# A change to a kernel

A Trainium2 kernel in Tile for eight cores. Each change is traced through the code before it is run; then its result is given, and at the end why.

## The inputs

From the reference program:

~~~python
kernel_name = 'mk_adaln_ffn_d1_seqx_r4_f74301'
_drawn_inputs = setup_float32
def setup_float32(seed: int=0):
    np.random.seed(seed)
    _w = jnp.asarray
    def _rec_inputs():
        import jax
        import jax.numpy as jnp
        _rk = jax.random.key(0)
        x = -1.394e-06 + 0.9999 * jax.random.normal(jax.random.fold_in(_rk, 1), (16, 256, 512), jnp.float32)
        _lenS = 256 - jax.random.randint(jax.random.fold_in(_rk, 7), (16,), 0, max(1, 256 // 4) + 1, jnp.int32)
        _lenS2 = 256 - jax.random.randint(jax.random.fold_in(_rk, 8), (16,), 0, max(1, 256 // 4) + 1, jnp.int32)
        cond_2048 = -0.00499425 + 1.0058 * jax.random.normal(jax.random.fold_in(_rk, 11), (16, 512), jnp.float32)
        return (x, cond_2048)
    x, cond_2048 = _rec_inputs()
    def _L0_cond_setup():
        import jax, jax.numpy as jnp
        import numpy as np
        B, T, D = (16, 128, 512)
        key = jax.random.key(0)
        k0, k1, k2, k3 = jax.random.split(key, 4)
        scale = 1.0 / np.sqrt(D)
        return {'initial_state': jax.random.normal(k0, (B, D), jnp.float32), 'inputs': jax.random.normal(k1, (B, T, D), jnp.float32), 'W_ih': jax.random.normal(k2, (D, 3 * D), jnp.float32) * scale, 'W_hh': jax.random.normal(k3, (D, 3 * D), jnp.float32) * scale, 'b_ih': jnp.zeros((3 * D,), jnp.float32), 'b_hh': jnp.zeros((3 * D,), jnp.float32)}
    _L0_cond_all = _L0_cond_setup()
    _L0_cond_in = {k: v for k, v in _L0_cond_all.items() if k in ('W_ih', 'W_hh', 'b_ih', 'b_hh')}
    del _L0_cond_all
    def _L0_ffn_setup():
        import jax, jax.numpy as jnp
        import numpy as np
        IN_F, OUT_F = (512, 512)
        N_EXPERTS, RANK, TOP_K = (8, 128, 2)
        key = jax.random.key(0)
        k_x, k_r, k_a, k_b = jax.random.split(key, 4)
        hidden_states = jax.random.normal(k_x, (4, 1024, IN_F), dtype=jnp.float32)
        router_w = jax.random.normal(k_r, (IN_F, N_EXPERTS), dtype=jnp.float32) * IN_F ** (-0.5)
        Wa = jax.random.normal(k_a, (N_EXPERTS, IN_F, RANK), dtype=jnp.float32) * IN_F ** (-0.5)
        Wb = jax.random.normal(k_b, (N_EXPERTS, RANK, OUT_F), dtype=jnp.float32) * RANK ** (-0.5)
        return {'hidden_states': hidden_states, 'router_w': router_w, 'Wa': Wa, 'Wb': Wb}
    _L0_ffn_all = _L0_ffn_setup()
    _L0_ffn_in = {k: v for k, v in _L0_ffn_all.items() if k in ('router_w', 'Wa', 'Wb')}
    del _L0_ffn_all
    return {'x': x, 'cond_2048': cond_2048, 'L0_cond_W_ih': _L0_cond_in['W_ih'], 'L0_cond_W_hh': _L0_cond_in['W_hh'], 'L0_cond_b_ih': _L0_cond_in['b_ih'], 'L0_cond_b_hh': _L0_cond_in['b_hh'], 'L0_ffn_router_w': _L0_ffn_in['router_w'], 'L0_ffn_Wa': _L0_ffn_in['Wa'], 'L0_ffn_Wb': _L0_ffn_in['Wb']}
def setup_float32(seed=0):
    import zlib
    import numpy as np
    out = dict(_drawn_inputs(seed))
    spreads = {'L0_cond_b_ih': (0.0, 0.1), 'L0_cond_b_hh': (0.0, 0.1)}
    factors = {}
    for name, (base, spread) in spreads.items():
        noise = np.random.default_rng([zlib.crc32(name.encode()), seed]).standard_normal(out[name].shape)
        drawn = base * np.exp(spread * noise) if base else spread * noise
        out[name] = jnp.asarray(drawn.astype(out[name].dtype))
    for name, factor in factors.items():
        out[name] = (out[name] * factor).astype(out[name].dtype)
    return out
def setup_inputs():
    return {k: jnp.asarray(v).astype(jnp.bfloat16) for k, v in setup_float32(0).items()}
~~~

## The kernel

This version passes the check below. Parts that the changes do not touch are left out, as marked.

~~~python
from concourse import bass, mybir
from concourse.kernels.custom_comms.mesh import tile_mesh_allgather_device
from concourse.libnrt import PhysicalAddress, get_dma_mask_from_physical
from concourse.masks import make_identity
from concourse.replica_groups import logical_to_physical_core_id
BF = mybir.dt.bfloat16
FP = mybir.dt.float16
F32 = mybir.dt.float32
U32 = mybir.dt.uint32
I32 = mybir.dt.int32
ACT = mybir.ActivationFunctionType
ALU = mybir.AluOpType
ENG = mybir.EngineType
L = 8
SWEEPS = 3
FIRST = 6
TOL = 2.0 ** -8
REDO = 30
STEP_PE = "iZ0 iN0 iN1 iZ1 iR1 iR0 Z00 R10 R00 N00 R01 N01 R11 N11 Z01 N10 Z11 Z10".split()
STEP_ACT = "r0 r1 z0 c0 n0 z1 c1 n1".split()
STEP_DVE = "t0 u0 t1 y0 u1 m0 h0 y1 m1 h1".split()
def input_shard_spec():
    b = ("core_a", "core_b", "hbm")
    return {"x": (b, None, None), "cond_2048": (b, None)}
def place(s):
    if s == 7:
        return 3, 0
    if s == 6:
        return 3, 64
    return s // 2, 64 * (s % 2)
def home(s):
    s = (s + 1) % L
    return s // 2, 64 * (s % 2)
def route_to_rank0(arm):
    me = arm.logical % 8
    phys = logical_to_physical_core_id(arm.logical - me, arm.node_id_4)
    root = PhysicalAddress.from_phys(phys, node_id=arm.node_id_4)
    return me, root, get_dma_mask_from_physical(arm.pa.phys, phys)
HOP = {"PA": .2, "PV": .2, "AV": .152, "VA": .128, "VV": .128, "VP": .149, "AG": .18, "GV": .076, "VG": .15, "AS": .1, "SS": 2.0, "SV": 2.2,
       "PP": 0., "AP": .1, "AA": .15, "GP": .15, "GA": .15, "GG": .1}
class Op:
    def __init__(self, eng, dur, fn, main):
        self.eng, self.dur, self.fn, self.main = eng, dur, fn, main
        self.deps, self.users, self.at, self.rank, self.lift = set(), [], None, 0.0, 0.0
    def ready(self, memo):
        t = memo.get(self)
        if t is None:
            t = 0.0
            for d in self.deps:
                e = (d.at if d.at is not None else d.ready(memo)) + d.dur
                t = max(t, e + HOP.get(d.eng + self.eng, .15))
            memo[self] = t
        return t
class Plan:
    def __init__(self):
        self.ops, self.writer, self.readers = [], {}, {}
    def add(self, eng, dur, fn, r=(), w=(), main=False):
        o = Op(eng, dur, fn, main)
        for k in r:
            if k in self.writer:
                o.deps.add(self.writer[k])
            self.readers.setdefault(k, []).append(o)
        for k in w:
            if k in self.writer:
                o.deps.add(self.writer[k])
            o.deps.update(q for q in self.readers.get(k, ()) if q is not o)
            self.writer[k], self.readers[k] = o, []
        for d in o.deps:
            d.users.append(o)
        o.num = len(self.ops)
        self.ops.append(o)
        return o
    def arrival(self, at, key):
        o = self.add("D", 0.0, None, [], [key])
        o.at = at
    def order(self, queues, slack, free):
        for o in reversed(self.ops):
            o.rank = max((u.rank + HOP.get(o.eng + u.eng, .15) for u in o.users), default=0.) + o.dur
        for o in self.ops:
            o.rank += o.lift
        pos = dict.fromkeys("PAVGS", 0)
        free = dict(free)
        miss = {o: sum(d.at is None for d in o.deps) for o in self.ops}
        open_ = {e: {o for o in self.ops if o.eng == e and not o.main and not miss[o]} for e in "PAVGS"}
        done = []
        total = sum(o.eng != "D" for o in self.ops)
        while len(done) < total:
            best = stuck = None
            memo = {}
            for e in "PAVGS":
                q = queues.get(e, ())
                head = q[pos[e]] if pos[e] < len(q) else None
                ht = max(free[e], head.ready(memo)) if head else None
                fill = None
                for o in open_[e]:
                    t = max(free[e], o.ready(memo))
                    key = (max(t, free[e] + .04), -o.rank, o.num)
                    if fill is None or key < fill[0]:
                        fill = (key, t, o)
                if fill and (head is None or fill[1] + fill[2].dur <= ht + slack):
                    c = (fill[1], e, fill[2])
                elif head is not None and not miss[head]:
                    c = (ht, e, head)
                else:
                    if fill and (stuck is None or fill[1] < stuck[0]):
                        stuck = (fill[1], e, fill[2])
                    continue
                if best is None or c[0] < best[0]:
                    best = c
            t, e, o = best or stuck
            o.at = t
            free[e] = t + o.dur
            if o.main:
                pos[e] += 1
            else:
                open_[e].remove(o)
            for u in o.users:
                miss[u] -= 1
                if not miss[u] and not u.main:
                    open_[u.eng].add(u)
            done.append(o)
        done.sort(key=lambda o: (o.at, o.num))
        return done
def kernel(tc, ins, outs):
    nc = tc.nc
    x, cond = ins["x"], ins["cond_2048"]
    out = outs[0]
    with tc.sbuf_pool(name="w", bufs=1) as wp, tc.psum_pool(name="ps", bufs=1) as ps, \
            tc.tile_pool(name="dr", bufs=1, space=bass.MemoryType.DRAM) as dp:
        BK = [ps.tile([128, 512], F32, name=f"B{i}") for i in range(8)]
        X, Y = BK[6], BK[7]
        zeros = wp.tile([128, 512], BF, name="zeros")
        nc.vector.memset(zeros[:], 0.0)
        bias2 = wp.tile([2, 1536], BF, name="bias2")
        xt = [wp.tile([128, 512], BF, name=f"xt{t}") for t in range(4)]
        xf = [wp.tile([128, 512], BF, name=f"xf{t}") for t in range(4)]
        xr = x[:, :, :].rearrange("b (j s) d -> s j b d", s=L)
        def load_x(t):
            for s in range(L):
                tt, off = place(s)
                if tt == t:
                    nc.sync.dma_start(out=xt[t][off:off + 64, :], in_=xr[s])
        wi = [wp.tile([128, 1536], BF, name=f"wi{k}") for k in range(4)]
        wh = [wp.tile([128, 1536], BF, name=f"wh{k}") for k in range(4)]
        def load_w(dst, name, k):
            nc.sync.dma_start(out=dst[k][:], in_=ins[name][128 * k:128 * k + 128, :])
        small = wp.tile([32, 128], BF, name="small")
        rw = wp.tile([128, 4, 8], BF, name="rw")
        wa = wp.tile([128, 8, 4, 128], BF, name="wa")
        wb = wp.tile([128, 8, 512], BF, name="wb")
        for i, n in enumerate(("L0_cond_b_ih", "L0_cond_b_hh")):
            nc.scalar.dma_start(out=bias2[i:i + 1, :], in_=ins[n][:].rearrange("(o m) -> o m", o=1))
        with tc.manual_schedule(engines={ENG.SP}):
# ... lines 154 to 157 left out
            load_w(wi, "L0_cond_W_ih", 2)
            nc.sync.dma_start(out=small[0:8, :], in_=cond[:, :].rearrange("b (k p) -> (b k) p", p=128))
            for i, n in enumerate(("L0_cond_b_ih", "L0_cond_b_hh")):
                nc.sync.dma_start(out=small[8 + 12 * i:20 + 12 * i, :], in_=ins[n][:].rearrange("(m p) -> m p", p=128))
            load_w(wi, "L0_cond_W_ih", 3)
            load_x(3)
            for k in range(4):
                load_w(wh, "L0_cond_W_hh", k)
            load_x(0)
            nc.sync.dma_start(out=rw[:], in_=ins["L0_ffn_router_w"][:, :].rearrange("(k p) e -> p k e", p=128))
            nc.sync.dma_start(out=wa[:], in_=ins["L0_ffn_Wa"][:, :, :].rearrange("e (k p) r -> p e k r", p=128))
            nc.sync.dma_start(out=wb[:], in_=ins["L0_ffn_Wb"][:, :, :].rearrange("e r d -> r e d"))
            for s in (7, 0, 1, 2, 3, 4, 5, 6):
                t, off = home(s)
                nc.sync.dma_start(out=xf[t][off:off + 64, :], in_=xr[s])
        plan = Plan()
        for key, at in ((("x", 1), 3.9), (("b",), 4.2), (("wi", 0), 5.2), (("wi", 1), 6.4), (("x", 2), 6.9), (("wi", 2), 8.0),
                        (("small",), 8.2), (("wi", 3), 9.3), (("x", 3), 9.7), (("wh", 0), 10.9), (("wh", 1), 12.1),
                        (("wh", 2), 13.3), (("wh", 3), 14.5), (("x", 0), 15.0), (("rw",), 15.3), (("wa",), 21.2), (("wb",), 24.5),
                        (("xf", 0), 26.), (("xf", 1), 27.), (("xf", 2), 28.), (("xf", 3), 29.)):
            plan.arrival(at, key)
        ident = wp.tile([128, 128], BF, name="ident")
        make_identity(nc, ident[:])
        ident16 = wp.tile([128, 128], FP, name="ident16")
        nc.vector.tensor_copy(ident16[:], ident[:])
        ones1 = wp.tile([128, 1], BF, name="ones1")
        nc.vector.memset(ones1[:], 1.0)
        row01 = wp.tile([2, 128], BF, name="row01")
        row0 = wp.tile([2, 128], BF, name="row0")
        nc.vector.memset(row01[:], 1.0)
        nc.vector.memset(row0[:], 0.0)
        nc.vector.memset(row0[0:1, :], 1.0)
        neghalf = wp.tile([128, 1], F32, name="neghalf")
        nc.vector.memset(neghalf[:], -0.5)
        iota = wp.tile([128, 8], F32, name="iota")
        for e in range(8):
            nc.gpsimd.memset(iota[:, e:e + 1], float(e))
        cpad = wp.tile([128, 4, 128], FP, name="cpad")
        nc.gpsimd.memset(cpad[:], 0.0)
        for i in range(10):
            nc.tensor.matmul(X[:], zeros[:, 0:128], zeros[:], start=True, stop=True)
        hist = [wp.tile([128, 4, 130], FP, name=f"hist{t}") for t in range(4)]
        last = wp.tile([128, 4, 64], FP, name="last")
        bcol = wp.tile([128, 24], F32, name="bcol")
        brz = wp.tile([128, 8], F32, name="brz")
        bhc = bcol[:, 20:24]
        bhn = wp.tile([128, 4, 64], BF, name="bhn")
        gi = [[wp.tile([128, 4, 128], FP, name=f"gi{t}_{g}") for g in range(3)] for t in range(4)]
        xT = [wp.tile([128, 4, 128], BF, name=f"xT{t}") for t in range(4)]
        def m4(b):
            return b[:].rearrange("p (m n) -> p m n", m=4)
        def bank_key(b):
            return ("RNZ"[b // 2], b % 2) if b < 6 else ("XY"[b - 6], 0)
        def turn(t, b):
            ptb = BK[b][:].bitcast(BF)
            def pe():
                for k in range(4):
                    nc.tensor.transpose(ptb[:, 128 * k:128 * k + 128], xt[t][:, 128 * k:128 * k + 128], ident[:])
            plan.add("P", .264, pe, [("x", t)], [bank_key(b)])
            plan.add("V", .331, lambda: nc.vector.tensor_copy(xT[t][:].rearrange("p k n -> p (k n)"), ptb[:, 0:512]),
                     [bank_key(b)], [("xT", t)])
        def project_bias(g, b):
            pg = m4(BK[b])
            def pe():
                for m in range(4):
                    nc.tensor.matmul(pg[:, m, :], bias2[:, 512 * g + 128 * m:512 * g + 128 * m + 128],
                                     (row0 if g == 2 else row01)[:], start=(m == 0), stop=False, skip_group_check=True)
            plan.add("P", .264, pe, [("b",)], [bank_key(b)])
        def project(t, g, k, b, first=False):
            pg = m4(BK[b])
            def pe():
# ... lines 229 to 232 left out
        def project_out_bias(t, g, b):
            plan.add("V", .602, lambda: nc.vector.tensor_tensor(
                gi[t][g][:], m4(BK[b]), brz[:, 4 * g:4 * g + 4].unsqueeze(2).to_broadcast([128, 4, 128]), ALU.add),
                [bank_key(b), ("brz",)], [("gi", t, g)])
        def project_out(t, g, b, eng):
            f = nc.scalar.copy if eng == "A" else nc.vector.tensor_copy
            plan.add(eng, .478 if eng == "A" else .6, lambda: f(gi[t][g][:], m4(BK[b])), [bank_key(b)], [("gi", t, g)])
        HS = [slice(0, 2), slice(2, 4)]
        def state(s):
            t, off = home(s)
            off += 2 if t == 0 else 0
            return hist[t][:, :, off:off + 64]
        sc = {}
        def scan_gates(t, banks):
            for nm in ("r", "z", "c", "u", "n", "v"):
                sc[nm, t] = wp.tile([128, 4, 128], FP, name=f"sc{nm}{t}")
            S = lambda nm, h: sc[nm, t][:, HS[h], :]
            P = [m4(BK[b]) for b in banks]
            K = [bank_key(b) for b in banks]
# ... lines 252 to 255 left out
                    plan.add("V", .263, lambda m=m: nc.vector.scalar_tensor_tensor(
                        sc["u", t][:, m, :], sc["r", t][:, m, :], bcol[:, 20 + m:21 + m], P[2][:, m, :], ALU.mult, ALU.add),
                        [k("r"), K[2], ("bhc",)], [k("u") + (m,)])
# ... lines 259 to 263 left out
                plan.add("V", .135, lambda h=h: nc.vector.tensor_scalar(S("c", h), S("z", h), -1.0, 1.0, ALU.mult, ALU.add),
                         [k("z")], [k("c")])
                plan.add("V", .202, lambda h=h: nc.vector.tensor_mul(S("v", h), S("c", h), S("n", h)), [k("c"), k("n")], [k("v")])
        G1, G2, G3 = (0, 1, 2), (3, 4, 5), (6, 7, 0)
        turn(1, 6)
        for G in (G1, G2):
# ... lines 270 to 272 left out
        for t, G in ((1, G1), (2, G2)):
# ... lines 274 to 278 left out
            plan.add("P", .066, lambda: nc.tensor.transpose(pstb[:, 0:32], small[:], ident[0:32, 0:32]), [("small",)], [("X", 0)])
            plan.add("V", .07, lambda: nc.vector.tensor_copy(bcol[:], pstb[:, 8:32]), [("X", 0)], [("bhc",)])
            plan.add("V", .073, lambda: nc.vector.tensor_copy(hist[0][:, :, 0:2], pstb[:, 0:8].rearrange("p (b k) -> p k b", b=2)),
                     [("X", 0)], [("h0",)])
            plan.add("V", .2, lambda: nc.vector.tensor_copy(bhn[:], bhc.unsqueeze(2).to_broadcast([128, 4, 64])), [("bhc",)], [("bhn",)])
            plan.add("V", .07, lambda: nc.vector.tensor_add(brz[:], bcol[:, 0:8], bcol[:, 12:20]), [("bhc",)], [("brz",)])
# ... lines 285 to 290 left out
        for h in range(2):
            cur, ck = sc["v", 1][:, HS[h], 0:64], ("v", 1, h, "sc")
            for s in range(3, FIRST):
                t, off = place(s)
                p = wp.tile([128, 2, 64], FP, name=f"scp{s}{h}")
                k = lambda nm: (nm, t, h, "sc")
                new = state(s)[:, HS[h], :]
                plan.add("V", .135, lambda p=p, cur=cur, t=t, off=off, h=h: nc.vector.tensor_mul(
                    p[:], sc["z", t][:, HS[h], off:off + 64], cur), [k("z"), ck], [("p", s, h)])
                plan.add("V", .135, lambda p=p, new=new, t=t, off=off, h=h: nc.vector.tensor_add(
                    new, p[:], sc["v", t][:, HS[h], off:off + 64]), [k("v"), ("p", s, h)], [("h", s, h)])
# ... lines 302 to 304 left out
        def project_all(t, banks):
            for g, b in zip((2, 1, 0), banks):
                if g == 2:
                    project_bias(g, b)
                for k in range(4):
                    project(t, g, k, b, g < 2 and k == 0)
                if g == 2:
                    project_out(t, g, b, "A")
                else:
                    project_out_bias(t, g, b)
        project_all(3, G3)
        tmp = [{(nm, h): wp.tile([128, 2, 64], FP, name=f"{nm}{h}{i}") for nm in "rzctnuymh" for h in range(2)}
# ... lines 317 to 319 left out
        GI = {"R": 0, "Z": 1, "N": 2}
        def step(plan, i, s):
            T = tmp[i % 2]
            tt, off = place(s)
            before = hist[0][:, :, 0:64] if s == 0 else state(s - 1)
            hk = [("h", (s - 1) % L, q) for q in range(2)]
            nk = [("h", s, q) for q in range(2)]
            ops = {}
            def add(name, eng, dur, fn, r, w):
                ops[name] = plan.add(eng, dur, fn, r, w, main=True)
            def inject(name, g, h):
                rhs = bhn[:, HS[h], :] if g == "N" else gi[tt][GI[g]][:, HS[h], off:off + 64]
                add(name, "P", .066, lambda: nc.tensor.matmul(gate[g, h], ident[:], rhs, start=True, stop=False,
                                                              skip_group_check=True),
                    [("bhn",)] if g == "N" else [("gi", tt, GI[g])], [(g, h)])
            def group(name, g, h, kh):
                def fn():
                    for m in range(2):
                        for k in (2 * kh, 2 * kh + 1):
                            c0 = 512 * GI[g] + 128 * (2 * h + m)
                            nc.tensor.matmul(gate[g, h][:, m, :], wh[k][:, c0:c0 + 128], before[:, k, :],
                                             start=False, stop=False, skip_group_check=True)
                add(name, "P", .132, fn, [hk[kh], ("wh", 2 * kh), ("wh", 2 * kh + 1)] + ([("h0",)] if s == 0 else []), [(g, h)])
            def tt_(name, op, eng, dur, o, a, b, r, w):
                e = nc.gpsimd if eng == "G" else nc.vector
                add(name, eng, dur, lambda: e.tensor_tensor(o, a, b, op), r, w)
            for name in STEP_PE:
                if name[0] == "i":
                    inject(name, name[1], int(name[2]))
                else:
                    group(name, name[0], int(name[1]), int(name[2]))
            for h in range(2):
                q = str(h)
                k = lambda n: (n, h, i % 2)
                old = before[:, HS[h], :]
                new = state(s)[:, HS[h], :]
                def act(name, src, func, dur, r, scale=1.0):
                    o = T[name[0], h][:]
                    add(name, "A", dur, lambda: nc.scalar.activation(o, src, func, scale=scale), r, [k(name[0])])
                act("r" + q, gate["R", h], ACT.Sigmoid, .158, [("R", h)])
                act("z" + q, gate["Z", h], ACT.Sigmoid, .158, [("Z", h)])
                if "c" + q in STEP_ACT:
                    act("c" + q, gate["Z", h], ACT.Sigmoid, .158, [("Z", h)], scale=-1.0)
                else:
                    add("c" + q, "V", .102, lambda h=h: nc.vector.tensor_scalar(T["c", h][:], T["z", h][:], -1.0, 1.0, ALU.mult, ALU.add),
                        [k("z")], [k("c")])
                tt_("t" + q, ALU.mult, "V", .202, T["t", h][:], T["r", h][:], gate["N", h], [k("r"), ("N", h)], [k("t")])
                tt_("u" + q, ALU.add, "V", .135, T["u", h][:], T["t", h][:], gi[tt][2][:, HS[h], off:off + 64],
                    [k("t"), ("gi", tt, 2)], [k("u")])
                act("n" + q, T["u", h][:], ACT.Tanh, .2, [k("u")])
                tt_("y" + q, ALU.mult, "V" if "y" + q in STEP_DVE else "G", .135 if "y" + q in STEP_DVE else .383,
                    T["y", h][:], T["z", h][:], old, [k("z"), hk[h]], [k("y")])
                tt_("m" + q, ALU.mult, "V", .135, T["m", h][:], T["c", h][:], T["n", h][:], [k("c"), k("n")], [k("m")])
                tt_("h" + q, ALU.add, "V", .135, new, T["m", h][:], T["y", h][:], [k("m"), k("y")], [nk[h]])
            return ops
        gc = {nm: wp.tile([128, 4, 64], FP, name=f"g{nm}") for nm in "rzctunym"}
        def check_step(plan):
            tt, off = place(7)
            P = {"R": BK[4][:, 0:256], "Z": BK[4][:, 256:512], "N": BK[5][:, 0:256]}
            P = {g: v.rearrange("p (m n) -> p m n", m=4) for g, v in P.items()}
            K = {"R": bank_key(4), "Z": bank_key(4), "N": bank_key(5)}
            before, old = state(6), [("h", 6, q) for q in range(2)]
            for g in "RZN":
                def f(g=g):
                    rhs = bhn[:] if g == "N" else gi[tt][GI[g]][:, :, off:off + 64]
                    nc.tensor.matmul(P[g], ident[:], rhs, start=(g != "Z"), stop=False, skip_group_check=True)
                plan.add("P", .132, f, [("bhn",)] if g == "N" else [("gi", tt, GI[g])], [K[g]])
            for g in "RNZ":
                for m in range(4):
                    def f(g=g, m=m):
                        c0 = 512 * GI[g] + 128 * m
                        for k in range(4):
                            nc.tensor.matmul(P[g][:, m, :], wh[k][:, c0:c0 + 128], before[:, k, :],
                                             start=False, stop=False, skip_group_check=True)
                    plan.add("P", .132, f, old, [K[g]])
            T = {nm: t[:] for nm, t in gc.items()}
            for nm, g, sc_ in (("r", "R", 1.0), ("z", "Z", 1.0), ("c", "Z", -1.0)):
                plan.add("A", .264, lambda nm=nm, g=g, sc_=sc_: nc.scalar.activation(T[nm], P[g], ACT.Sigmoid, scale=sc_),
                         [K[g]], [("gc", nm)])
            def tt_(o, a, b, op, dur, r, w):
                plan.add("V", dur, lambda: nc.vector.tensor_tensor(o, a, b, op), r, w)
            tt_(T["t"], T["r"], P["N"], ALU.mult, .33, [("gc", "r"), K["N"]], [("gc", "t")])
            tt_(T["u"], T["t"], gi[tt][2][:, :, off:off + 64], ALU.add, .2, [("gc", "t"), ("gi", tt, 2)], [("gc", "u")])
            plan.add("A", .3, lambda: nc.scalar.activation(T["n"], T["u"], ACT.Tanh), [("gc", "u")], [("gc", "n")])
            tt_(T["y"], T["z"], before, ALU.mult, .2, [("gc", "z")] + old, [("gc", "y")])
            tt_(T["m"], T["c"], T["n"], ALU.mult, .2, [("gc", "c"), ("gc", "n")], [("gc", "m")])
            tt_(last[:], T["m"], T["y"], ALU.add, .2, [("gc", "m"), ("gc", "y")], ["last"])
        every = wp.tile([128, 8, 4, 512], BF, name="every")
        mine = every[:, 0]
        copy = wp.tile([128, 4, 512], BF, name="copy")
        orr = out[:, :, :].rearrange("(r b) (j s) d -> s j b r d", b=2, s=L)
        class Ffn:
            def __init__(self, t):
                self.t = t
                self.h = hist[t][:, :, 2:130] if t == 0 else hist[t][:, :, 0:128]
                self.slots = [s for s in range(L) if home(s)[0] == t]
                def tl(name, shape, dt):
                    return wp.tile(shape, dt, name=f"{name}_{t}")
                self.hsq = tl("hsq", [128, 4, 128], BF)
                self.ls = tl("ls", [128, 9], F32)
                self.rin = tl("rin", [128, 1], F32)
                self.mx = tl("mx", [128, 8], F32)
                self.ix = tl("ix", [128, 8], U32)
                self.ixf = tl("ixf", [128, 2], F32)
                self.df = tl("df", [128, 1], F32)
                self.ww = tl("ww", [128, 2], F32)
                self.c1 = tl("c1", [128, 8], F32)
                self.c2 = tl("c2", [128, 8], F32)
                self.cT = tl("cT", [8, 128], FP)
                self.dr = dp.tile([8, 128], FP, name=f"dr_{t}")
                self.bs = tl("bs", [128, 8, 128], FP)
                self.V = tl("V", [128, 8, 128], BF)
            def adder(self, plan):
                t = self.t
                def add(eng, dur, fn, r, w):
                    plan.add(eng, dur, fn, [(a, t) if isinstance(a, str) else a for a in r],
                             [(a, t) if isinstance(a, str) else a for a in w])
                return add, nc.vector, t, self.h, lambda q: [("h", s, q) for s in self.slots]
            def route(self, plan, bank):
                add, V, t, H, hk = self.adder(plan)
                F0, B = BK[bank], bank_key(bank)
                for q in range(2):
                    add("V", .202, lambda q=q: V.tensor_mul(self.hsq[:, HS[q], :], H[:, HS[q], :], H[:, HS[q], :]),
                        hk(q), [("hsq", t, q)])
                lg = F0
                for q in range(2):
                    def f(q=q):
                        for k in (2 * q, 2 * q + 1):
                            nc.tensor.matmul(lg[:, 0:8], H[:, k, :], rw[:, k, :], start=(k == 0), stop=False, skip_group_check=True)
                    add("P", .066, f, hk(q) + [("rw",)], [B])
                for q in range(2):
                    def f(q=q):
                        for k in (2 * q, 2 * q + 1):
                            nc.tensor.matmul(lg[:, 8:9], self.hsq[:, k, :], ones1[:], start=False, stop=(k == 3), skip_group_check=True)
                    add("P", .066, f, [("hsq", t, q)], [B])
                add("V", .074, lambda: V.tensor_copy(self.ls[:], lg[:, 0:9]), [B], ["ls"])
                add("V", .069, lambda: V.tensor_scalar_max(self.rin[:], self.ls[:, 8:9], 1e-24), ["ls"], ["rin"])
                add("G", .505, lambda: nc.gpsimd.tensor_tensor(self.rin[:], self.rin[:], neghalf[:], ALU.pow), ["rin"], ["rin"])
                self.pow = plan.ops[-1]
                add("V", .077, lambda: V.max(self.mx[:], self.ls[:, 0:8]), ["ls"], ["mx"])
                add("V", .077, lambda: V.max_index(self.ix[:], self.mx[:], self.ls[:, 0:8]), ["ls", "mx"], ["ix"])
                add("V", .07, lambda: V.tensor_copy(self.ixf[:], self.ix[:, 0:2]), ["ix"], ["ixf"])
                add("V", .13, lambda: V.scalar_tensor_tensor(self.df[:], self.mx[:, 0:1], self.mx[:, 1:2], self.rin[:],
                                                             ALU.subtract, ALU.mult), ["mx", "rin"], ["df"])
                add("A", .094, lambda: nc.scalar.activation(self.ww[:, 0:1], self.df[:], ACT.Sigmoid), ["df"], ["w0"])
                add("A", .094, lambda: nc.scalar.activation(self.ww[:, 1:2], self.df[:], ACT.Sigmoid, scale=-1.0), ["df"], ["w1"])
                add("V", .194, lambda: V.tensor_scalar(self.c1[:], iota[:], self.ixf[:, 0:1], self.ww[:, 0:1],
                                                       ALU.is_equal, ALU.mult), ["ixf", "w0"], ["c1"])
                add("V", .194, lambda: V.tensor_scalar(self.c2[:], iota[:], self.ixf[:, 1:2], self.ww[:, 1:2],
                                                       ALU.is_equal, ALU.mult), ["ixf", "w1"], ["c2"])
                add("V", .077, lambda: V.tensor_add(cpad[:, t, 0:8], self.c1[:], self.c2[:]), ["c1", "c2"], ["cp"])
                pcb = F0[:].bitcast(FP)
                add("P", .066, lambda: nc.tensor.transpose(pcb[:, 0:128], cpad[:, t, :], ident16[:]), ["cp"], [B])
                add("A", .158, lambda: nc.scalar.copy(self.cT[:], pcb[0:8, 0:128]), [B], ["cT"])
                add("S", .56, lambda: nc.sync.dma_start(out=self.dr[:, :], in_=self.cT[:]), ["cT"], ["dr"])
                add("S", .56, lambda: nc.sync.dma_start(
                    out=self.bs[:].rearrange("p e n -> p (e n)"),
                    in_=self.dr[:, :].rearrange("e n -> (e n)").partition_broadcast(128)), ["dr"], ["bs"])
                self.routed = plan.ops[-1]
            def experts(self, plan, ub, ob):
                add, V, t, H, hk = self.adder(plan)
                for q in range(2):
                    U, uk = m4(BK[ub[q]]), bank_key(ub[q])
                    for e in range(4):
                        def f(e=e, U=U, q=q):
                            for k in range(4):
                                nc.tensor.matmul(U[:, e, :], wa[:, 4 * q + e, k, :], H[:, k, :], start=(e == 0 and k == 0),
                                                 stop=(e == 3 and k == 3), skip_group_check=True)
                        add("P", .264, f, hk(0) + hk(1) + [("wa",)], [uk])
                    for i in range(0, 4, 2):
                        j = 4 * q + i
                        add("V", .335, lambda i=i, j=j, U=U: V.tensor_mul(self.V[:, j:j + 2, :], U[:, i:i + 2, :], self.bs[:, j:j + 2, :]),
                            [uk, "bs"], [("V", t, j)])
                self.end = []
                n = 512 // len(ob)
                for i, b in enumerate(ob):
                    O, ok = BK[b][:, 0:n], bank_key(b)
                    for e in range(8):
                        add("P", .262 / len(ob), lambda e=e, i=i, O=O: nc.tensor.matmul(
                            O, self.V[:, e, :], wb[:, e, n * i:n * i + n], start=(e == 0), stop=(e == 7)),
                            [("V", t, e - e % 2), ("wb",)], [ok])
                    for c in range(0, n, 256):
                        d = slice(n * i + c, n * i + c + 256)
                        add("V", .335, lambda c=c, d=d, O=O: V.tensor_add(mine[:, t, d], O[:, c:c + 256], xf[t][:, d]),
                            [ok, ("xf", t)], [("mine", t, d.start)])
                    self.end.append(plan.ops[-1])
        dd = wp.tile([128, 4, 64], FP, name="dd")
        dm = wp.tile([128, 2], FP, name="dm")
        dms = wp.tile([128, 8, 2], FP, name="dms")
        dx = wp.tile([128, 1], FP, name="dx")
        fm = wp.tile([1, 8], F32, name="fm")
        fl = wp.tile([1, 1], I32, name="fl")
        def plan_check():
            V = nc.vector
            plan.add("V", .2, lambda: V.tensor_sub(dd[:], last[:], state(7)),
                     ["last"] + [("h", 7, q) for q in range(2)], ["dd"])
            plan.add("V", .33, lambda: V.tensor_reduce(dm[:, 0:1], dd[:], mybir.AxisListType.XY, ALU.max, apply_absolute_value=True),
                     ["dd"], ["dm"])
            plan.add("V", .07, lambda: V.tensor_copy(dm[:, 1:2], dm[:, 0:1]), ["dm"], ["dm2"])
            return plan.ops[-1]
        def any_differs():
            nc.vector.tensor_reduce(dx[:], dms[:], mybir.AxisListType.XY, ALU.max)
            nc.tensor.matmul(BK[0][0:1, 0:128], dx[:], ident16[:], start=True, stop=True)
            nc.vector.max(fm[:], BK[0][0:1, 0:128])
            nc.vector.tensor_scalar(fl[:], fm[:, 0:1], TOL, None, ALU.is_gt)
            return nc.values_load(fl[0:1, 0:1], min_val=0, max_val=1)
        def send(cc, sem, t, c0, c1):
            for arm in tc.SwitchCoreId([ENG.Pool, ENG.SP]):
                me, root, mask = route_to_rank0(arm)
                if me:
                    cc.remote_dma(every[:, me, t, c0:c1], every[:, 0, t, c0:c1], remote_sem=cc.sems[sem], pid=root.pnc,
                                  routing_id=root.rid, dma_engine_mask=mask)
                else:
                    total = 0
                    for r in range(1, 8):
                        p = logical_to_physical_core_id(arm.logical + r, arm.node_id_4)
                        total += bin(get_dma_mask_from_physical(p, arm.pa.phys)).count("1")
                    if sem == 0:
                        cc.wait_entry_barrier(synchronizes=[every[:, 1:8]])
                    cc.wait_inc(cc.sems[sem], total, acquire=[every[:, 1:8, t, c0:c1]])
                    for s in range(L):
                        tt, off = home(s)
                        if tt == t:
                            for b in range(2):
                                nc.sync.dma_start(out=orr[s][:, b, :, c0:c1], in_=every[off + b:off + 64:2, :, t, c0:c1])
        queues = {"P": [], "A": [], "V": [], "G": []}
        def queue(ops):
            for e, names in (("P", STEP_PE), ("A", STEP_ACT), ("V", STEP_DVE)):
                queues[e] += [ops[n] for n in names]
            queues["G"] += [o for o in ops.values() if o.eng == "G"]
        seq = [(False, s) for s in range(FIRST, L)]
        for w in range(SWEEPS):
            seq += [(w == SWEEPS - 1, s) for s in range(L)]
        turn(0, 6)
        project_all(0, (7, 6, 7))
        first_ffn = len(plan.ops)
        ffn = [Ffn(t) for t in range(4)]
        for i, (final, s) in enumerate(seq[:-1]):
            queue(step(plan, i, s))
        skip = set()
        def lifted(by, f, *a):
            n = len(plan.ops)
            f(*a)
            for o in plan.ops[n:]:
                o.lift = by
        lifted(110, ffn[0].route, plan, 6)
        lifted(100, ffn[0].experts, plan, (7, 6), (7,))
        lifted(110, ffn[1].route, plan, 6)
        lifted(110, ffn[2].route, plan, 6)
        lifted(110, ffn[3].route, plan, 0)
        lifted(60, ffn[1].experts, plan, (6, 1), (7,))
        lifted(40, ffn[2].experts, plan, (2, 3), (6,))
        n = len(plan.ops)
        lifted(30, check_step, plan)
        lifted(30, plan_check)
        check = plan.ops[-1]
        skip.update(plan.ops[n:])
        ffn[3].experts(plan, (0, 1), (2,))
        order = plan.order(queues, .03, {"P": 4.9, "A": 4.7, "V": 2.5, "G": 2.5, "S": 20.})
        with tc.collective(replica_groups=[list(range(8))], shared_outs=[every[:, 1:8], dms[:]], sems=5) as cc:
            with tc.manual_schedule(engines={ENG.PE, ENG.Activation, ENG.DVE, ENG.Pool, ENG.SP}):
                def flags():
                    cc.remote_dma_broadcast_einops(dms[:], dm[:], remote_sem=cc.sems[4], repeat="R p f -> S p R f")
                jobs = [({ffn[t].end[0], ffn[3].pow, ffn[3].routed}, lambda t=t: send(cc, t, t, 0, 512)) for t in range(4)]
                jobs.append(({check, ffn[3].pow}, flags))
                jobs.append(({check, ffn[3].end[0]}, lambda: cc.wait_inc(cc.sems[4], 16, acquire=[dms[:]])))
                seen = set()
                for o in order:
                    o.fn()
                    seen.add(o)
                    for j in [j for j in jobs if j[0] <= seen]:
                        jobs.remove(j)
                        j[1]()
                flag = any_differs()
        with tc.If(flag > 0):
            nc.vector.tensor_copy(state(7), last[:])
            with tc.For_i(0, REDO, 1):
                for s in range(L):
                    p2 = Plan()
                    step(p2, s, s)
                    for o in p2.ops:
                        o.fn()
            for o in plan.ops[first_ffn:]:
                if not o.main and o not in skip:
                    o.fn()
            nc.vector.tensor_copy(copy[:], mine)
            tile_mesh_allgather_device(tc, every[:].rearrange("p r t d -> p r (t d)"), copy[:].rearrange("p t d -> p (t d)"),
                                       "R p f -> S p R f", replica_groups=[list(range(8))])
            for s in range(L):
                t, off = home(s)
                for b in range(2):
                    nc.sync.dma_start(out=orr[s][:, b, :, :], in_=every[off + b:off + 64:2, :, t, :])
~~~

## The check

Each version is built for the chip and then run in the instruction-level simulator with its race detector on. The run must end, and the outputs must be finite and agree with the reference within bounds. A version can fail by a data race, a semaphore race, a deadlock, NaN or inf, wrong values, a read of memory that it has not written, or a refusal by the build. The simulator fills memory that was never written with NaN and refuses most reads of bytes that still belong to an earlier tile. Tile gives a tile its slot at its first write; tiles of one tag take their slots in the order in which the code first writes them, while other ready work may be reordered; a deadlock over slots is found when the kernel is built.

## Change 1, to the kernel above

~~~diff
--- before.py
+++ after.py
@@ -36,7 +36,7 @@
     phys = logical_to_physical_core_id(arm.logical - me, arm.node_id_4)
     root = PhysicalAddress.from_phys(phys, node_id=arm.node_id_4)
     return me, root, get_dma_mask_from_physical(arm.pa.phys, phys)
-HOP = {"PA": .2, "PV": .2, "AV": .152, "VA": .128, "VV": .128, "VP": .149, "AG": .18, "GV": .076, "VG": .15, "AS": .1, "SS": 2.0, "SV": 2.2,
+HOP = {"PA": .2, "PV": .2, "AV": .152, "VA": .128, "VV": .128, "VP": .149, "AG": .18, "GV": .076, "VG": .15, "AS": .1, "SS": 1.55, "SV": 2.4,
        "PP": 0., "AP": .1, "AA": .15, "GP": .15, "GA": .15, "GG": .1}
 class Op:
     def __init__(self, eng, dur, fn, main):
@@ -133,7 +133,7 @@
         nc.vector.memset(zeros[:], 0.0)
         bias2 = wp.tile([2, 1536], BF, name="bias2")
         xt = [wp.tile([128, 512], BF, name=f"xt{t}") for t in range(4)]
-        xf = [wp.tile([128, 512], BF, name=f"xf{t}") for t in range(4)]
+        xf = wp.tile([128, 4, 512], BF, name="xf")
         xr = x[:, :, :].rearrange("b (j s) d -> s j b d", s=L)
         def load_x(t):
             for s in range(L):
@@ -169,7 +169,7 @@
             nc.sync.dma_start(out=wb[:], in_=ins["L0_ffn_Wb"][:, :, :].rearrange("e r d -> r e d"))
             for s in (7, 0, 1, 2, 3, 4, 5, 6):
                 t, off = home(s)
-                nc.sync.dma_start(out=xf[t][off:off + 64, :], in_=xr[s])
+                nc.sync.dma_start(out=xf[off:off + 64, t, :], in_=xr[s])
         plan = Plan()
         for key, at in ((("x", 1), 3.9), (("b",), 4.2), (("wi", 0), 5.2), (("wi", 1), 6.4), (("x", 2), 6.9), (("wi", 2), 8.0),
                         (("small",), 8.2), (("wi", 3), 9.3), (("x", 3), 9.7), (("wh", 0), 10.9), (("wh", 1), 12.1),
@@ -192,7 +192,7 @@
         iota = wp.tile([128, 8], F32, name="iota")
         for e in range(8):
             nc.gpsimd.memset(iota[:, e:e + 1], float(e))
-        cpad = wp.tile([128, 4, 128], FP, name="cpad")
+        cpad = wp.tile([128, 5, 128], FP, name="cpad")
         nc.gpsimd.memset(cpad[:], 0.0)
         for i in range(10):
             nc.tensor.matmul(X[:], zeros[:, 0:128], zeros[:], start=True, stop=True)
@@ -373,17 +373,16 @@
                 tt_("h" + q, ALU.add, "V", .135, new, T["m", h][:], T["y", h][:], [k("m"), k("y")], [nk[h]])
             return ops
         gc = {nm: wp.tile([128, 4, 64], FP, name=f"g{nm}") for nm in "rzctunym"}
-        def check_step(plan):
-            tt, off = place(7)
+        def whole_step(plan, gates, before, new, r=(), w=()):
             P = {"R": BK[4][:, 0:256], "Z": BK[4][:, 256:512], "N": BK[5][:, 0:256]}
             P = {g: v.rearrange("p (m n) -> p m n", m=4) for g, v in P.items()}
             K = {"R": bank_key(4), "Z": bank_key(4), "N": bank_key(5)}
-            before, old = state(6), [("h", 6, q) for q in range(2)]
+            r = list(r)
             for g in "RZN":
                 def f(g=g):
-                    rhs = bhn[:] if g == "N" else gi[tt][GI[g]][:, :, off:off + 64]
-                    nc.tensor.matmul(P[g], ident[:], rhs, start=(g != "Z"), stop=False, skip_group_check=True)
-                plan.add("P", .132, f, [("bhn",)] if g == "N" else [("gi", tt, GI[g])], [K[g]])
+                    nc.tensor.matmul(P[g], ident[:], bhn[:] if g == "N" else gates[GI[g]], start=(g != "Z"), stop=False,
+                                     skip_group_check=True)
+                plan.add("P", .132, f, [], [K[g]])
             for g in "RNZ":
                 for m in range(4):
                     def f(g=g, m=m):
@@ -391,7 +390,7 @@
                         for k in range(4):
                             nc.tensor.matmul(P[g][:, m, :], wh[k][:, c0:c0 + 128], before[:, k, :],
                                              start=False, stop=False, skip_group_check=True)
-                    plan.add("P", .132, f, old, [K[g]])
+                    plan.add("P", .132, f, r, [K[g]])
             T = {nm: t[:] for nm, t in gc.items()}
             for nm, g, sc_ in (("r", "R", 1.0), ("z", "Z", 1.0), ("c", "Z", -1.0)):
                 plan.add("A", .264, lambda nm=nm, g=g, sc_=sc_: nc.scalar.activation(T[nm], P[g], ACT.Sigmoid, scale=sc_),
@@ -399,19 +398,23 @@
             def tt_(o, a, b, op, dur, r, w):
                 plan.add("V", dur, lambda: nc.vector.tensor_tensor(o, a, b, op), r, w)
             tt_(T["t"], T["r"], P["N"], ALU.mult, .33, [("gc", "r"), K["N"]], [("gc", "t")])
-            tt_(T["u"], T["t"], gi[tt][2][:, :, off:off + 64], ALU.add, .2, [("gc", "t"), ("gi", tt, 2)], [("gc", "u")])
+            tt_(T["u"], T["t"], gates[2], ALU.add, .2, [("gc", "t")], [("gc", "u")])
             plan.add("A", .3, lambda: nc.scalar.activation(T["n"], T["u"], ACT.Tanh), [("gc", "u")], [("gc", "n")])
-            tt_(T["y"], T["z"], before, ALU.mult, .2, [("gc", "z")] + old, [("gc", "y")])
+            tt_(T["y"], T["z"], before, ALU.mult, .2, [("gc", "z")] + r, [("gc", "y")])
             tt_(T["m"], T["c"], T["n"], ALU.mult, .2, [("gc", "c"), ("gc", "n")], [("gc", "m")])
-            tt_(last[:], T["m"], T["y"], ALU.add, .2, [("gc", "m"), ("gc", "y")], ["last"])
+            tt_(new, T["m"], T["y"], ALU.add, .2, [("gc", "m"), ("gc", "y")], w)
+        def gates_of(s):
+            tt, off = place(s)
+            return [gi[tt][g][:, :, off:off + 64] for g in range(3)]
+        def check_step(plan):
+            whole_step(plan, gates_of(7), state(6), last[:], [("h", 6, q) for q in range(2)], ["last"])
         every = wp.tile([128, 8, 4, 512], BF, name="every")
         mine = every[:, 0]
         copy = wp.tile([128, 4, 512], BF, name="copy")
         orr = out[:, :, :].rearrange("(r b) (j s) d -> s j b r d", b=2, s=L)
         class Ffn:
-            def __init__(self, t):
-                self.t = t
-                self.h = hist[t][:, :, 2:130] if t == 0 else hist[t][:, :, 0:128]
+            def __init__(self, t, h, x, y):
+                self.t, self.h, self.x, self.y = t, h, x, y
                 self.slots = [s for s in range(L) if home(s)[0] == t]
                 def tl(name, shape, dt):
                     return wp.tile(shape, dt, name=f"{name}_{t}")
@@ -428,6 +431,7 @@
                 self.cT = tl("cT", [8, 128], FP)
                 self.dr = dp.tile([8, 128], FP, name=f"dr_{t}")
                 self.bs = tl("bs", [128, 8, 128], FP)
+                self.us = tl("us", [128, 8, 128], FP)
                 self.V = tl("V", [128, 8, 128], BF)
             def adder(self, plan):
                 t = self.t
@@ -471,8 +475,8 @@
                 pcb = F0[:].bitcast(FP)
                 add("P", .066, lambda: nc.tensor.transpose(pcb[:, 0:128], cpad[:, t, :], ident16[:]), ["cp"], [B])
                 add("A", .158, lambda: nc.scalar.copy(self.cT[:], pcb[0:8, 0:128]), [B], ["cT"])
-                add("S", .56, lambda: nc.sync.dma_start(out=self.dr[:, :], in_=self.cT[:]), ["cT"], ["dr"])
-                add("S", .56, lambda: nc.sync.dma_start(
+                add("S", .38, lambda: nc.sync.dma_start(out=self.dr[:, :], in_=self.cT[:]), ["cT"], ["dr"])
+                add("S", .38, lambda: nc.sync.dma_start(
                     out=self.bs[:].rearrange("p e n -> p (e n)"),
                     in_=self.dr[:, :].rearrange("e n -> (e n)").partition_broadcast(128)), ["dr"], ["bs"])
                 self.routed = plan.ops[-1]
@@ -481,15 +485,18 @@
                 for q in range(2):
                     U, uk = m4(BK[ub[q]]), bank_key(ub[q])
                     for e in range(4):
-                        def f(e=e, U=U, q=q):
-                            for k in range(4):
-                                nc.tensor.matmul(U[:, e, :], wa[:, 4 * q + e, k, :], H[:, k, :], start=(e == 0 and k == 0),
-                                                 stop=(e == 3 and k == 3), skip_group_check=True)
-                        add("P", .264, f, hk(0) + hk(1) + [("wa",)], [uk])
+                        for kh in range(2):
+                            def f(e=e, U=U, q=q, kh=kh):
+                                for k in (2 * kh, 2 * kh + 1):
+                                    nc.tensor.matmul(U[:, e, :], wa[:, 4 * q + e, k, :], H[:, k, :], start=(e == 0 and k == 0),
+                                                     stop=(e == 3 and k == 3), skip_group_check=True)
+                            add("P", .132, f, hk(kh) + [("wa",)], [uk])
                     for i in range(0, 4, 2):
                         j = 4 * q + i
-                        add("V", .335, lambda i=i, j=j, U=U: V.tensor_mul(self.V[:, j:j + 2, :], U[:, i:i + 2, :], self.bs[:, j:j + 2, :]),
-                            [uk, "bs"], [("V", t, j)])
+                        add("A", .264, lambda i=i, j=j, U=U: nc.scalar.copy(self.us[:, j:j + 2, :], U[:, i:i + 2, :]),
+                            [uk], [("us", t, j)])
+                        add("V", .202, lambda j=j: V.tensor_mul(self.V[:, j:j + 2, :], self.us[:, j:j + 2, :], self.bs[:, j:j + 2, :]),
+                            [("us", t, j), "bs"], [("V", t, j)])
                 self.end = []
                 n = 512 // len(ob)
                 for i, b in enumerate(ob):
@@ -500,7 +507,7 @@
                             [("V", t, e - e % 2), ("wb",)], [ok])
                     for c in range(0, n, 256):
                         d = slice(n * i + c, n * i + c + 256)
-                        add("V", .335, lambda c=c, d=d, O=O: V.tensor_add(mine[:, t, d], O[:, c:c + 256], xf[t][:, d]),
+                        add("V", .335, lambda c=c, d=d, O=O: V.tensor_add(self.y[:, d], O[:, c:c + 256], self.x[:, d]),
                             [ok, ("xf", t)], [("mine", t, d.start)])
                     self.end.append(plan.ops[-1])
         dd = wp.tile([128, 4, 64], FP, name="dd")
@@ -552,36 +559,32 @@
             seq += [(w == SWEEPS - 1, s) for s in range(L)]
         turn(0, 6)
         project_all(0, (7, 6, 7))
-        first_ffn = len(plan.ops)
-        ffn = [Ffn(t) for t in range(4)]
+        ffn = [Ffn(t, hist[t][:, :, 2:130] if t == 0 else hist[t][:, :, 0:128], xf[:, t, :], mine[:, t, :]) for t in range(4)]
         for i, (final, s) in enumerate(seq[:-1]):
             queue(step(plan, i, s))
-        skip = set()
         def lifted(by, f, *a):
             n = len(plan.ops)
             f(*a)
             for o in plan.ops[n:]:
                 o.lift = by
         lifted(110, ffn[0].route, plan, 6)
-        lifted(100, ffn[0].experts, plan, (7, 6), (7,))
+        lifted(100, ffn[0].experts, plan, (7, 7), (2,))
         lifted(110, ffn[1].route, plan, 6)
         lifted(110, ffn[2].route, plan, 6)
         lifted(110, ffn[3].route, plan, 0)
-        lifted(60, ffn[1].experts, plan, (6, 1), (7,))
-        lifted(40, ffn[2].experts, plan, (2, 3), (6,))
-        n = len(plan.ops)
-        lifted(30, check_step, plan)
-        lifted(30, plan_check)
+        lifted(60, ffn[1].experts, plan, (7, 7), (3,))
+        lifted(40, ffn[2].experts, plan, (7, 6), (2,))
+        check_step(plan)
+        plan_check()
         check = plan.ops[-1]
-        skip.update(plan.ops[n:])
-        ffn[3].experts(plan, (0, 1), (2,))
-        order = plan.order(queues, .03, {"P": 4.9, "A": 4.7, "V": 2.5, "G": 2.5, "S": 20.})
+        lifted(30, ffn[3].experts, plan, (1, 0), (3,))
+        order = plan.order(queues, .05, {"P": 4.9, "A": 4.7, "V": 2.5, "G": 2.5, "S": 20.})
         with tc.collective(replica_groups=[list(range(8))], shared_outs=[every[:, 1:8], dms[:]], sems=5) as cc:
             with tc.manual_schedule(engines={ENG.PE, ENG.Activation, ENG.DVE, ENG.Pool, ENG.SP}):
                 def flags():
                     cc.remote_dma_broadcast_einops(dms[:], dm[:], remote_sem=cc.sems[4], repeat="R p f -> S p R f")
-                jobs = [({ffn[t].end[0], ffn[3].pow, ffn[3].routed}, lambda t=t: send(cc, t, t, 0, 512)) for t in range(4)]
-                jobs.append(({check, ffn[3].pow}, flags))
+                jobs = [({ffn[t].end[0], *(f.pow for f in ffn), *(f.routed for f in ffn)}, lambda t=t: send(cc, t, t, 0, 512)) for t in range(4)]
+                jobs.append(({check, ffn[3].end[0]}, flags))
                 jobs.append(({check, ffn[3].end[0]}, lambda: cc.wait_inc(cc.sems[4], 16, acquire=[dms[:]])))
                 seen = set()
                 for o in order:
@@ -592,17 +595,45 @@
                         j[1]()
                 flag = any_differs()
         with tc.If(flag > 0):
-            nc.vector.tensor_copy(state(7), last[:])
+            V = nc.vector
+            gl = wp.tile([128, L, 3, 4, 64], FP, name="gl")
+            hl = wp.tile([128, L, 4, 64], FP, name="hl")
+            gn = wp.tile([128, 3, 4, 64], FP, name="gnow")
+            cur = wp.tile([128, 4, 64], FP, name="cur")
+            new = wp.tile([128, 4, 64], FP, name="new")
+            ht = wp.tile([128, 4, 4, 128], FP, name="ht")
+            hn = wp.tile([128, 4, 128], FP, name="hn")
+            xn = wp.tile([128, 512], BF, name="xn")
+            yn = wp.tile([128, 512], BF, name="yn")
+            def run(p):
+                for o in p.ops:
+                    o.fn()
+            for s in range(L):
+                for g in range(3):
+                    V.tensor_copy(gl[:, s, g], gates_of(s)[g])
+            V.tensor_copy(state(7), last[:])
             with tc.For_i(0, REDO, 1):
-                for s in range(L):
+                V.tensor_copy(cur[:], hist[0][:, :, 0:64])
+                with tc.For_i(0, L, 1) as s:
+                    V.tensor_copy(gn[:], gl[:, bass.ds(s, 1)].rearrange("p o g k n -> p (o g) k n"))
                     p2 = Plan()
-                    step(p2, s, s)
-                    for o in p2.ops:
-                        o.fn()
-            for o in plan.ops[first_ffn:]:
-                if not o.main and o not in skip:
-                    o.fn()
-            nc.vector.tensor_copy(copy[:], mine)
+                    whole_step(p2, [gn[:, g] for g in range(3)], cur[:], new[:])
+                    run(p2)
+                    V.tensor_copy(cur[:], new[:])
+                    V.tensor_copy(hl[:, bass.ds(s, 1)].rearrange("p o k n -> p (o k) n"), new[:])
+                V.tensor_copy(state(7), hl[:, 7])
+            for s in range(L):
+                t, off = home(s)
+                V.tensor_copy(ht[:, t, :, off:off + 64], hl[:, s])
+            again = Ffn(4, hn[:], xn[:], yn[:])
+            with tc.For_i(0, 4, 1) as t:
+                V.tensor_copy(hn[:], ht[:, bass.ds(t, 1)].rearrange("p o k n -> p (o k) n"))
+                V.tensor_copy(xn[:], xf[:, bass.ds(t, 1)].rearrange("p o d -> p (o d)"))
+                p2 = Plan()
+                again.route(p2, 0)
+                again.experts(p2, (1, 2), (3,))
+                run(p2)
+                V.tensor_copy(copy[:, bass.ds(t, 1)].rearrange("p o d -> p (o d)"), yn[:])
             tile_mesh_allgather_device(tc, every[:].rearrange("p r t d -> p r (t d)"), copy[:].rearrange("p t d -> p (t d)"),
                                        "R p f -> S p R f", replica_groups=[list(range(8))])
             for s in range(L):
~~~

### Trace

1. The diff in order.
- `HOP` gets new SS and SV costs, which only the planner reads.
- `xf` becomes one tile [128,4,512], and its eight DMAs write `xf[off:off + 64, t, :]`.
- `cpad` gets a fifth row.
- `check_step` is generalised to `whole_step` (banks 4 and 5), and `gates_of` is new.
- `Ffn` takes h, x and y, and gains `us`.
- The two routing DMAs get planned durations of .38.
- In `experts`, the U matmuls split by half, ScalarE copies U to `us`, and VectorE multiplies `us` by `bs`.
- The expert banks become (7,7)->2, (7,7)->3, (7,6)->2 and (1,0)->3. Lifts and slack change.
- The triggers of the send and flags jobs change.
- The redo branch gets new tiles, a nested `For_i` over s, and a `For_i` over t with a fifth `Ffn`.

2. `xf`: does each read meet its write? s=7 gives `home` (0,0), s=0 gives (0,64), s=3 gives (2,0), s=6 gives (3,64). The eight boxes cover all 128 partitions of all four t. The reader in the plan is `self.x[:, d]` with `xf[:, t, :]`, the same bytes as the old `xf[t][:, d]`. Closed.

3. `whole_step` in the check drops the keys ("bhn",) and ("gi",...). Could an inject be planned before `gi[3]` exists? It writes K, that is ("Z",0) or ("Z",1), after every step has been added to those keys. The last step 7 in `seq[:-1]` already needed ("gi",3,...), and the last writers of the Z keys come later in the chain. `place(7)` is (3,0), so `gates_of(7)` is the same slice as before. R starts bank 4 and Z does not; the Z write depends on the R write through the shared key, so Z overwrites on cleared bits. `r` still carries ("h",6,q), and `w` is ["last"]. The group is unchanged.

4. U accumulation with both halves in bank 7. The first trip, e=0 kh=0, runs k=0 with start, then k=1. The next op, kh=1, adds k=2 and k=3. A middle trip, e=1 kh=0 k=0, has no start: its columns 128-255 had their bits cleared by the first start, so it overwrites and k=1..3 add. The last, e=3 kh=1 k=3, stops. Each op writes `uk`, so the planner keeps this sequence, and matmuls complete in program order by the Trainium skill's TensorE page.

5. Does q=1's start in bank 7 destroy U of q=0 too early? The two copies `nc.scalar.copy(self.us[:, j:j + 2, :], U[:, i:i + 2, :])` read [uk] for j=0 and 2. The q=1 write of uk takes both readers as dependencies, so it is emitted after them, and Tile places the semaphore. `us` is written as j=0,2,4,6, two rows each, so all 8 rows precede their multiply under the key ("us", t, j). `hk(kh)` matches k in (2kh, 2kh+1), because `HS[h]` is those two rows. An fp16 ScalarE output to SBUF and two fp16 SBUF inputs on VectorE, all from partition 0, are legal.

6. Output banks 2 and 3 belong to the N gates by `bank_key`. Could ffn 0's output overwrite a live gate? `experts` is added after all steps, so its write to ("N",0) waits for the last step's matmul and the read by t0. It loses overlap, not order. ffn 2 writes bank 2 after ffn 0's two adds, and ffn 3 writes bank 3 after ffn 1's. ffn 3's U bank 0 comes after its own route in bank 0. The gate tiles' definition is left out; Tile also tracks the real PSUM banks, in the order in which the ops are emitted.

7. Can `order` get stuck? Main ops depend only on ops added earlier, all of them before the ffn ops, and `STEP_PE`, `STEP_ACT` and `STEP_DVE` are unchanged. Non-main ops form an acyclic list. Slack .05 only changes which ready op is chosen. The sort by (at, num) respects positive durations.

8. Job triggers. send(t) now needs every pow and every routed, so no routing DMA or Pool pow is queued behind a root wait. `end[0]` is the second add (c=256). The c=0 add has the same inputs, lift and rank and a lower num, so it is emitted first. Is send(0) first on the root, where the entry barrier is? ffn 0's U holds bank 7 before ffn 1's and ffn 2's, and it has lift 100 against 60 and 40. If several become due together, list order gives t=0 first.

9. Flags: both later jobs have the set {check, ffn[3].end[0]}, and `flags` stands before its wait in the list. If end[0] arrives last, send(3) precedes both. The root then waits for the peers' send(3), which each peer issues before its own flag wait and without needing the root's flags. The root then broadcasts, and every core reaches 16. No cycle. The semaphores and counts are as before.

10. SBUF in bytes.
- Fixed tiles through `copy`: zeros and bias2 4096; xt and xf 8192; wi and wh 24576; small and rw 320; wa and wb 16384; identities and rows 1024; little columns about 224; cpad 1280; hist 4160; last and bhn 1024; gi 12288; xT 4096; scan tiles 12288 if two calls; scp 1536; tmp 9216; gc 4096; every 32768; copy 4096. That is about 141,660.
- Five `Ffn` of about 7744 give 38,720; dd and the flag tiles about 670.
- Redo: gl 12288, hl 4096, gn 1536, cur and new 1024, ht 4096, hn 1024, xn and yn 2048 = 26,112.
- The total is about 207,170 against about 212,800. About 5.5 KiB remain. It fits on the printed tiles; a helper's scratch is not visible.

11. Redo shapes. `gl[:, bass.ds(s, 1)]` is [128,1,3,4,64]; merging (o g) is legal since o has size 1, giving [128,3,4,64] = gn. hl's slice becomes [128,4,64], xf's [128,512]. All are free-axis offsets, so partitions stay on dim 0. `cur` starts as `hist[0][:, :, 0:64]`, which holds h0 in columns 0:2 and state 7 shifted by one group: the `before` of s=0. Trip s=0 writes hl row 0, s=3 row 3, s=7 row 7; then `state(7)` takes `hl[:, 7]`.

12. `Ffn(4, ...)`: `slots` is empty, so `hk` is empty, and row 4 of cpad exists and was zeroed. `ht` at `home(s)` gives hn the layout that hist t had (for t=0 without the two leading columns). Row t of `copy` is filled from yn, and all four rows precede the gather. The removed `first_ffn` and `skip` had no other reader. The names `cur` and `new` are rebound only after the printed scan lambdas, which bind theirs as defaults, have been emitted.

13. Does the branch run? The sweeps, TOL and main arithmetic are unchanged apart from the rounding of U to fp16, which does not enter `dd`. If the passing version left the flag at 0, it stays 0; otherwise steps 11 and 12 give the same result.

14. Weighing: no fault followed to failure. The riskiest new access is q=1's start in bank 7 over q=0's U, closed by the copies' `[uk]` read key. Remaining doubt is the builder's treatment of nested dynamic loops and the SBUF margin. The forecast is that the version should pass.

Verdict before the run: it passes the check (chance of passing: 75 in 100).

### Result

The version passed the check.

## Why change 1 passed

A near version deadlocked:

~~~text
concourse.bass_interp.DeadlockException: Deadlock detected!
Tile gn_5993 (needed by I-6050, InstTensorCopy from kernel.py::618) is waiting for a slot of tag 'gn' (without tag= or offset=, a tile's tag is its name) of pool 'w' (bufs=1); all of that tag's slots are held by gn_285.
If the tiles on a line above must be live at the same time, raise bufs= for their tag or give some of them another tag.
Core 0, ins I-6051, InstMatmult from kernel.py::383 deadlocked waiting for instruction I-6050, InstTensorCopy from kernel.py::618 to complete in instruction I-6051
[cut]
~~~

From that version to this one:

~~~diff
--- before.py
+++ after.py
@@ -599,5 +599,5 @@
             gl = wp.tile([128, L, 3, 4, 64], FP, name="gl")
             hl = wp.tile([128, L, 4, 64], FP, name="hl")
-            gn = wp.tile([128, 3, 4, 64], FP, name="gn")
+            gn = wp.tile([128, 3, 4, 64], FP, name="gnow")
             cur = wp.tile([128, 4, 64], FP, name="cur")
             new = wp.tile([128, 4, 64], FP, name="new")
~~~

The easiest place to break was the name of a new redo tile. The passing kernel already has `gc = {nm: wp.tile([128, 4, 64], FP, name=f"g{nm}") for nm in "rzctunym"}`, so the entry for n is a tile named `gn` in pool `w`, which has `bufs=1`. The message states the rule: without `tag=` or `offset=`, a tile's tag is its name, and one tag of this pool has one slot.

The near version also named the redo copy `gn`. Its message reports `gn_5993`, needed by the copy I-6050, waiting while `gn_285` holds the slot, with matmul I-6051 waiting for I-6050. By the printed names `gn_285` is `gc["n"]`, since no other tile shown has that name. `whole_step` reads the `gn` copy in `u`, then writes `T["n"]` and reads it in `m`, in the same loop body after the first write of the copy. The old tile is therefore still to be used when the new one wants its slot.

The only differing line is `gn = wp.tile([128, 3, 4, 64], FP, name="gnow")`. It gives the copy its own tag. No other new redo name (`gl`, `hl`, `cur`, `new`, `ht`, `hn`, `xn`, `yn`) equals a printed tile name, and the suffix `_4` keeps the fifth `Ffn` apart from the first four.

On a chip. No chip run of this version is shown, and a pass in the simulator leaves that open.

The trace in hindsight. The forecast was right, but the trace never met the decisive risk. Step 1 says "new tiles" without their names, step 10 counts `gc` and `gn` as separate bytes, and step 12 looks only at Python names `cur` and `new`; no step compares tile tags.

Step 9 is false in "The root then waits for the peers' send(3)": `wait_inc` only declares the count and holds no engine. The `nc.sync` output reads of `every[:, 1:8, t, c0:c1]` wait, as does `any_differs` for `dms`. Its 16 holds, 2 from each of 8 cores.

Step 8 rested the order of sends on bank 7 and on lifts. No printed dependency puts ffn 0's `end[0]` before ffn 1's, and in `order` a lift only breaks ties in time. Its "root wait" can hold the SP queue through those output reads; `wait_inc` itself puts no wait before a Pool pow. The recounted space sum holds: five times 7744 is 38,720, and 26,112 for the redo tiles.

The pass settles the doubts about nested loops and SBUF margin in the build.

To carry over. When a change adds a tile to a single-buffer pool, expand every f-string name in that pool and compare it with the new name. If they are equal, check whether the older tile is still used after the newer one's first write.
